# A change to a kernel

A Trainium2 kernel in raw Bass. Each change is traced through the code before it is run; then its result is given, and at the end why.

## The inputs

The reference program's inputs, by name, type and shape:

~~~text
x: float32 [128, 32, 128]
cond_1024: float32 [128, 128]
mask_BxSxSx11_ik0: int32 [128, 32, 32, 11]
L0_cond_W_self: float32 [128, 256]
L0_cond_b_self: float32 [128]
L0_cond_w_bias: float32 [11]
L0_cond_b_bias: float32 []
L0_cond_Wq: float32 [2, 128, 128]
L0_cond_bq: float32 [2, 128]
L0_cond_Wk: float32 [2, 128, 128]
L0_cond_bk: float32 [2, 128]
L0_cond_Wout: float32 [2, 16, 8, 128]
L0_cond_bout: float32 [2, 128]
L1_cond_Wqkv: float32 [128, 384]
L1_cond_Wproj: float32 [128, 128]
L1_cond_bproj: float32 [128]
L1_cond_W1: float32 [128, 512]
L1_cond_b1: float32 [512]
L1_cond_W2: float32 [512, 128]
L1_cond_b2: float32 [128]
L1_cond_g1: float32 [128]
L1_cond_be1: float32 [128]
L1_cond_g2: float32 [128]
L1_cond_be2: float32 [128]
L1_cond_Wada: float32 [128, 768]
L1_cond_bada: float32 [768]
L2_cond_ada_w: float32 [128, 768]
L2_cond_ada_b: float32 [768]
L2_cond_ssm_w1: float32 [128, 128]
L2_cond_ssm_b1: float32 [128]
L2_cond_ssm_w2: float32 [128, 128]
L2_cond_ssm_b2: float32 [128]
L2_cond_ff_w1: float32 [128, 256]
L2_cond_ff_b1: float32 [256]
L2_cond_ff_w2: float32 [256, 128]
L2_cond_ff_b2: float32 [128]
L3_cond_g1_w: float32 [128, 128]
L3_cond_g1_b: float32 [128]
L3_cond_b1_w: float32 [128, 128]
L3_cond_b1_b: float32 [128]
L3_cond_a1_w: float32 [128, 128]
L3_cond_a1_b: float32 [128]
L3_cond_g2_w: float32 [128, 128]
L3_cond_g2_b: float32 [128]
L3_cond_b2_w: float32 [128, 128]
L3_cond_b2_b: float32 [128]
L3_cond_a2_w: float32 [128, 128]
L3_cond_a2_b: float32 [128]
L3_cond_ln1_g: float32 [128]
L3_cond_ln1_b: float32 [128]
L3_cond_ln2_g: float32 [128]
L3_cond_ln2_b: float32 [128]
L3_cond_qkv_w: float32 [128, 384]
L3_cond_qkv_b: float32 [384]
L3_cond_proj_w: float32 [128, 128]
L3_cond_proj_b: float32 [128]
L3_cond_fc1_w: float32 [128, 512]
L3_cond_fc1_b: float32 [512]
L3_cond_fc2_w: float32 [512, 128]
L3_cond_fc2_b: float32 [128]
~~~

## The kernel

This version passes the check below.

~~~python
from contextlib import ExitStack
import numpy as np
import concourse.bass as bass
from concourse import mybir
F32 = mybir.dt.float32
BF16 = mybir.dt.bfloat16
I32 = mybir.dt.int32
ALU = mybir.AluOpType
ACT = mybir.ActivationFunctionType
AX_X = mybir.AxisListType.X
P = 128
B, S, D = 128, 32, 128
L = 11
NONGT = 20
H, HD = 16, 8
GH = 4
NG = H // GH
STREAMS = 2
T = 4
BT = P // S
NB = T * BT
C = T * P
NIT = B * S // (C * STREAMS)
VW = HD + 1
SCALE = float(HD) ** -0.5
NEG = 9000000000000000.0
CAUSAL = -float(2 ** 100)
PAIRS = 2
BLOCKS = [
    ("attn", 1, 0, None),
    ("mlp", 1, 4, "Gelu"),
    ("mlp", 2, 1, "Gelu"),
    ("mlp", 2, 2, "Gelu_apprx_tanh"),
    ("attn", 3, 0, None),
    ("mlp", 3, 4, "Gelu"),
]
NBLK = len(BLOCKS)
EPS = [1e-5, 1e-5, 1e-6, 1e-6, 1e-5, 1e-5]
VECTORS = [
    ("L0_cond_b_self", 1), ("L0_cond_bq", 2), ("L0_cond_bk", 2),
    ("L1_cond_bproj", 1), ("L1_cond_b1", 4), ("L1_cond_b2", 1), ("L1_cond_g1", 1), ("L1_cond_be1", 1),
    ("L1_cond_g2", 1), ("L1_cond_be2", 1), ("L1_cond_bada", 6),
    ("L2_cond_ada_b", 6), ("L2_cond_ssm_b1", 1), ("L2_cond_ssm_b2", 1), ("L2_cond_ff_b1", 2), ("L2_cond_ff_b2", 1),
    ("L3_cond_g1_b", 1), ("L3_cond_b1_b", 1), ("L3_cond_a1_b", 1), ("L3_cond_g2_b", 1), ("L3_cond_b2_b", 1),
    ("L3_cond_a2_b", 1), ("L3_cond_ln1_g", 1), ("L3_cond_ln1_b", 1), ("L3_cond_ln2_g", 1), ("L3_cond_ln2_b", 1),
    ("L3_cond_qkv_b", 3), ("L3_cond_proj_b", 1), ("L3_cond_fc1_b", 4), ("L3_cond_fc2_b", 1),
]
ROW = {}
NROWS = 0
for _name, _k in VECTORS:
    ROW[_name] = NROWS
    NROWS += _k
DIRECT = [
    ("L1_cond_Wqkv", 1, 384), ("L1_cond_Wproj", 1, 128), ("L1_cond_W1", 1, 512), ("L1_cond_W2", 4, 128),
    ("L2_cond_ssm_w1", 1, 128), ("L2_cond_ssm_w2", 1, 128), ("L2_cond_ff_w1", 1, 256), ("L2_cond_ff_w2", 2, 128),
    ("L3_cond_qkv_w", 1, 384), ("L3_cond_proj_w", 1, 128), ("L3_cond_fc1_w", 1, 512), ("L3_cond_fc2_w", 4, 128),
]
MODW = [("L1_cond_Wada", 6), ("L2_cond_ada_w", 6), ("L3_cond_g1_w", 1), ("L3_cond_b1_w", 1), ("L3_cond_a1_w", 1),
        ("L3_cond_g2_w", 1), ("L3_cond_b2_w", 1), ("L3_cond_a2_w", 1)]
ATTN_OF_BLOCK = {0: 2, 4: 3}
NATT = 4
def list_fills():
    names = ["xT", "qcT", "self"]
    for d in range(2):
        names += [f"q a{d}", f"k a{d}", f"v a{d}"]
    for d in range(2):
        names += [f"oA a{d}", f"oB a{d}"]
    names += ["self01", "self23"]
    for j, (kind, _, hidden, _) in enumerate(BLOCKS):
        names.append(f"xn{j}")
        if kind == "attn":
            a = ATTN_OF_BLOCK[j]
            names += [f"q a{a}", f"k a{a}", f"v a{a}", f"oA a{a}", f"oB a{a}", f"oT a{a}"]
        else:
            names += [f"h{j}.{u}" for u in range(hidden)]
        names += [f"y{j}", f"yT{j}"]
    return names
FILLS = list_fills()
NF = len(FILLS)
FILL = {name: n for n, name in enumerate(FILLS)}
assert NF % 2 == 0
HIDDEN_BEFORE = [sum(b[2] for b in BLOCKS[:j]) for j in range(NBLK + 1)]
NHID = HIDDEN_BEFORE[-1]
def list_stages():
    stages = [("graph_in", 0)]
    stages += [("qkv", 0), ("qkv", 1), ("scores", 0), ("softmax", 0), ("scores", 1), ("values", 0), ("softmax", 1),
               ("values", 1)]
    stages.append(("graph_out", 0))
    for j, (kind, *_rest) in enumerate(BLOCKS):
        stages += [("stats", j), ("norm", j), ("modulate", j)]
        if kind == "attn":
            a = ATTN_OF_BLOCK[j]
            stages += [("qkv", a), ("scores", a), ("softmax", a), ("values", a), ("project", j)]
        else:
            stages += [("hidden", j), ("down", j)]
        stages.append(("residual", j))
    stages.append(("store", 0))
    return stages
STAGES = list_stages()
LAG = 7
def order():
    out = []
    for n in range(len(STAGES) + LAG):
        if n < len(STAGES):
            out.append((*STAGES[n], 0))
        if n >= LAG:
            out.append((*STAGES[n - LAG], 1))
    return out
ORDER = order()
USES = [(a, s) for kind, a, s in ORDER if kind == "scores"]
SLOT = {use: n for n, use in enumerate(USES)}
assert USES[-1][0] == NATT - 1
NSLOT = len(SLOT)
def build(nc, t_in, out):
    with ExitStack() as ctx:
        def sb(name, shape, dt=F32):
            return ctx.enter_context(nc.sbuf_tensor(name, shape, dt))
        def sem(name):
            return ctx.enter_context(nc.semaphore(name))
        def per_stream(make, name, *args):
            return [make(f"{name}_{s}", *args) for s in range(STREAMS)]
        ident = sb("ident", [P, P])
        ident16 = sb("ident16", [P, P], BF16)
        col_i = sb("col_i", [P, P], I32)
        part_i = sb("part_i", [P, P], I32)
        col = sb("col", [P, P])
        part = sb("part", [P, P])
        part32 = sb("part32", [P, S])
        quad = sb("quad", [P, S])
        later = sb("later", [P, S])
        head_lo = sb("head_lo", [P, GH])
        head_hi = sb("head_hi", [P, GH])
        head_mask = sb("head_mask", [P, GH])
        seq_mask = sb("seq_mask", [P, BT])
        causal = sb("causal", [P, S], BF16)
        neg_half = sb("neg_half", [P, T])
        wait_slot = sb("wait_slot", [P, 1])
        zero_col = sb("zero_col", [P, 1])
        rows = sb("rows", [NROWS, D])
        cols = sb("cols", [P, NROWS])
        kb_head = sb("kb_head", [P, NATT, GH])
        qb_col = sb("qb_col", [P, NATT])
        wb = sb("wb", [P, L])
        bb = sb("bb", [P, 1])
        bout = sb("bout", [P, 2, D])
        bout_sum = sb("bout_sum", [P, D])
        w = {name: sb(f"w_{name}", [P, k, n]) for name, k, n in DIRECT}
        wT = sb("wT", [P, 8, D])
        cond_in = sb("cond_in", [P, D])
        condT = sb("condT", [P, B])
        siluT = sb("siluT", [P, B])
        sig = sb("sig", [P, B])
        mod = sb("mod", [P, 3 * NBLK, B])
        x_in = per_stream(sb, "x_in", [P, BT, D])
        q_in = per_stream(sb, "q_in", [P, BT, D])
        adj = per_stream(sb, "adj", [P, T * S, L], I32)
        u_sum = per_stream(sb, "u_sum", [P, T * S])
        c_sum = per_stream(sb, "c_sum", [P, T * S])
        edge = per_stream(sb, "edge", [P, 2, T, S])
        row_sum = per_stream(sb, "row_sum", [P, BT])
        row_flag = per_stream(sb, "row_flag", [P, BT])
        x = per_stream(sb, "x", [P, BT, D])
        xn = per_stream(sb, "xn", [P, BT, D])
        xm0 = per_stream(sb, "xm0", [P, C])
        xm = per_stream(sb, "xm", [P, C])
        xT = xm0
        sfT = xm
        stats = per_stream(sb, "stats", [P, T, 6])
        mv = per_stream(sb, "mv", [P, T, 2])
        veps = per_stream(sb, "veps", [P, T])
        rstd = per_stream(sb, "rstd", [P, T])
        mod_t = per_stream(sb, "mod_t", [P, 3 * NBLK, NB])
        mod_b = per_stream(sb, "mod_b", [P, 3 * NBLK, NB])
        qT = [per_stream(sb, f"qT{i}", [P, C]) for i in range(2)]
        kbd = [per_stream(sb, f"kbd{i}", [P, NB * GH * S]) for i in range(2)]
        v = [per_stream(sb, f"v{i}", [P, T, D]) for i in range(2)]
        vbd = [per_stream(sb, f"vbd{i}", [P, T * H, BT, VW]) for i in range(2)]
        prob_g = per_stream(sb, "prob_g", [P, NG, T * GH, S])
        prob = per_stream(sb, "prob", [P, NG, T * GH, S])
        probT = [[k[:].rearrange("p (g q n) -> p g q n", g=NG, n=S) for k in ks] for ks in kbd]
        adj_w = [q[:].rearrange("p g q m -> p (g q m)")[:, 0:T * S * L].rearrange("p (m l) -> p m l", l=L) for q in prob]
        mx = per_stream(sb, "mx", [P, NG, T * GH])
        recip = per_stream(sb, "recip", [P, 2, H // 2 * BT])
        o = [per_stream(sb, "o0", [P, BT, D]), xn]
        oT = per_stream(sb, "oT", [P, C])
        qcT = oT
        sfP = oT
        yT = [a[:].rearrange("p t f -> p (t f)") for a in v[0]]
        hT = [[prob[s][:, u].rearrange("p b m -> p (b m)") for u in range(4)] for s in range(STREAMS)]
        flat = [q[:] for q in kbd[0]]
        flat += [q[:].rearrange("p g b m -> p (g b m)") for q in prob]
        wmod, place = {}, {"L1_cond_Wada": (0, 0), "L2_cond_ada_w": (0, 6 * D)}
        for n_, (name_, _) in enumerate(MODW[2:]):
            place[name_] = (1, n_ * D)
        for name_, k_ in MODW:
            i_, at_ = place[name_]
            wmod[name_] = flat[i_][:, at_:at_ + k_ * D]
        raw = flat[2][:, 0:8 * D].rearrange("p (a i) -> p a i", a=8)
        sc1 = flat[3][:, 0:NBLK * B].rearrange("p (j b) -> p j b", j=NBLK)
        alpha = flat[3][:, NBLK * B:(NBLK + 2) * B].rearrange("p (j b) -> p j b", j=2)
        work = [[ctx.enter_context(nc.psum_tensor(f"work_{s}{i}", [P, C], F32)) for i in range(2)]
                for s in range(STREAMS)]
        score = ctx.enter_context(nc.psum_tensor("score", [P, NG, NB * S], F32))
        vec_loaded = sem("vec_loaded")
        bcast_loaded = sem("bcast_loaded")
        raw_loaded = sem("raw_loaded")
        wmod_loaded = sem("wmod_loaded")
        w_loaded = sem("w_loaded")
        const_step = sem("const_step")
        masks_step = sem("masks_step")
        ident16_ready = sem("ident16_ready")
        setup_filled = sem("setup_filled")
        cond_ready = sem("cond_ready")
        cols_ready = sem("cols_ready")
        sig_ready = sem("sig_ready")
        silu_ready = sem("silu_ready")
        wT_ready = sem("wT_ready")
        sc1_ready = sem("sc1_ready")
        alpha_ready = sem("alpha_ready")
        mod_ready = sem("mod_ready")
        x_loaded = per_stream(sem, "x_loaded")
        q_loaded = per_stream(sem, "q_loaded")
        adj_loaded = per_stream(sem, "adj_loaded")
        x_stored = per_stream(sem, "x_stored")
        filled = per_stream(sem, "filled")
        xT_ready = per_stream(sem, "xT_ready")
        qcT_ready = per_stream(sem, "qcT_ready")
        sf_ready = per_stream(sem, "sf_ready")
        q_ready = per_stream(sem, "q_ready")
        v_ready = per_stream(sem, "v_ready")
        kbd_ready = per_stream(sem, "kbd_ready")
        vbd_ready = per_stream(sem, "vbd_ready")
        exped = per_stream(sem, "exped")
        oT_ready = per_stream(sem, "oT_ready")
        h_ready = per_stream(sem, "h_ready")
        flag_ready = per_stream(sem, "flag_ready")
        rsum_ready = per_stream(sem, "rsum_ready")
        qm_ready = per_stream(sem, "qm_ready")
        adjw_ready = per_stream(sem, "adjw_ready")
        edge_step = per_stream(sem, "edge_step")
        edge_ready = per_stream(sem, "edge_ready")
        biased = per_stream(sem, "biased")
        maxed = per_stream(sem, "maxed")
        shifted = per_stream(sem, "shifted")
        turned = per_stream(sem, "turned")
        recip_ready = per_stream(sem, "recip_ready")
        o_ready = per_stream(sem, "o_ready")
        osum_step = per_stream(sem, "osum_step")
        out_step = per_stream(sem, "out_step")
        x_ready = per_stream(sem, "x_ready")
        stats_ready = per_stream(sem, "stats_ready")
        mv_ready = per_stream(sem, "mv_ready")
        veps_ready = per_stream(sem, "veps_ready")
        rstd_ready = per_stream(sem, "rstd_ready")
        xn_ready = per_stream(sem, "xn_ready")
        scaled = per_stream(sem, "scaled")
        xm_ready = per_stream(sem, "xm_ready")
        modc_ready = per_stream(sem, "modc_ready")
        y_ready = per_stream(sem, "y_ready")
        carrier = sem("carrier")
        scored = sem("scored")
        x_tok = t_in["x"].rearrange("(c t b) n f -> c t n b f", t=T, b=BT)
        out_tok = out.rearrange("(c t b) n f -> c t n b f", t=T, b=BT)
        adj_tok = t_in["mask_BxSxSx11_ik0"].rearrange("b n m l -> (b n) (m l)").rearrange(
            "(c t p) e -> c p t e", t=T, p=P)
        cond_tok = t_in["cond_1024"].rearrange("(c t b) f -> c t b f", t=T, b=BT)
        def vec(name, k=0):
            return cols[:, ROW[name] + k:ROW[name] + k + 1]
        def bank(s, name):
            return work[s][FILL[name] % 2]
        def count(it, per, k):
            return it * per + k
        def await_fill(eng, it, s, name):
            eng.wait_ge(filled[s], count(it, NF, FILL[name] + 1))
        def await_x(eng, it, s, k):
            eng.wait_ge(x_ready[s], count(it, NBLK + 1, k + 1))
        read_by = {"xT": (xT_ready, 1, 1), "qcT": (qcT_ready, 1, 1), "self": (sf_ready, 2, 2),
                   "self01": (out_step, 2, 1), "self23": (out_step, 2, 2)}
        for a_ in range(NATT):
            read_by[f"q a{a_}"] = (q_ready, NATT, a_ + 1)
            read_by[f"k a{a_}"] = (kbd_ready, NATT, a_ + 1)
            read_by[f"v a{a_}"] = (v_ready, NATT, a_ + 1)
            read_by[f"oA a{a_}"] = (o_ready, 2 * NATT, 2 * a_ + 1)
            read_by[f"oB a{a_}"] = (o_ready, 2 * NATT, 2 * a_ + 2)
        for j_, a_ in ATTN_OF_BLOCK.items():
            read_by[f"oT a{a_}"] = (oT_ready, 2, a_ - 1)
        for j_ in range(NBLK):
            read_by[f"xn{j_}"] = (scaled, NBLK, j_ + 1)
            read_by[f"y{j_}"] = (y_ready, NBLK, j_ + 1)
            read_by[f"yT{j_}"] = (x_ready, NBLK + 1, j_ + 3)
            for u_ in range(BLOCKS[j_][2]):
                read_by[f"h{j_}.{u_}"] = (h_ready, NHID, HIDDEN_BEFORE[j_] + u_ + 1)
        def await_bank(eng, it, s, name):
            n = FILL[name]
            if n < 2:
                await_x(eng, it, s, 0)
            else:
                signal, per, k = read_by[FILLS[n - 2]]
                eng.wait_ge(signal[s], count(it, per, k))
        def await_score_bank(eng, it, a, s, pair):
            n = SLOT[a, s]
            pa, ps = USES[n - 1]
            if n == 0:
                await_x(eng, it, ps, 0)
            elif pa < 2:
                eng.wait_ge(biased[ps], count(it, 2 * PAIRS, pa * PAIRS + pair + 1))
            else:
                eng.wait_ge(shifted[ps], count(it, NATT * PAIRS, pa * PAIRS + pair + 1))
        def await_pair(eng, it, a, s, pair):
            eng.wait_ge(scored, count(it, NSLOT * PAIRS, SLOT[a, s] * PAIRS + pair + 1))
        def q_weight(a):
            return {0: wT[:, 2, :], 1: wT[:, 3, :], 2: w["L1_cond_Wqkv"][:, 0, 0:D],
                    3: w["L3_cond_qkv_w"][:, 0, 0:D]}[a]
        def k_weight(a):
            return {0: wT[:, 4, :], 1: wT[:, 5, :], 2: w["L1_cond_Wqkv"][:, 0, D:2 * D],
                    3: w["L3_cond_qkv_w"][:, 0, D:2 * D]}[a]
        def v_weight(a):
            return {0: wT[:, 6, :], 1: wT[:, 7, :], 2: w["L1_cond_Wqkv"][:, 0, 2 * D:3 * D],
                    3: w["L3_cond_qkv_w"][:, 0, 2 * D:3 * D]}[a]
        def modw(j):
            layer, second = BLOCKS[j][1], j % 2
            if layer == 3:
                n = ("g2", "b2", "a2") if second else ("g1", "b1", "a1")
                return [wmod[f"L3_cond_{q}_w"] for q in n]
            m = wmod["L1_cond_Wada" if layer == 1 else "L2_cond_ada_w"]
            return [m[:, (3 * second + k) * D:(3 * second + k + 1) * D] for k in (1, 0, 2)]
        def modb(j):
            layer, second = BLOCKS[j][1], j % 2
            if layer == 3:
                n = ("g2", "b2", "a2") if second else ("g1", "b1", "a1")
                return [vec(f"L3_cond_{q}_b") for q in n]
            m = "L1_cond_bada" if layer == 1 else "L2_cond_ada_b"
            return [vec(m, 3 * second + k) for k in (1, 0, 2)]
        GAIN = {0: ("L1_cond_g1", "L1_cond_be1"), 1: ("L1_cond_g2", "L1_cond_be2"),
                4: ("L3_cond_ln1_g", "L3_cond_ln1_b"), 5: ("L3_cond_ln2_g", "L3_cond_ln2_b")}
        OUT_BIAS = ["L1_cond_bproj", "L1_cond_b2", "L2_cond_ssm_b2", "L2_cond_ff_b2", "L3_cond_proj_b",
                    "L3_cond_fc2_b"]
        HID_BIAS = [None, "L1_cond_b1", "L2_cond_ssm_b1", "L2_cond_ff_b1", None, "L3_cond_fc1_b"]
        UP = [None, "L1_cond_W1", "L2_cond_ssm_w1", "L2_cond_ff_w1", None, "L3_cond_fc1_w"]
        DOWN = [None, "L1_cond_W2", "L2_cond_ssm_w2", "L2_cond_ff_w2", None, "L3_cond_fc2_w"]
        PROJ = {0: "L1_cond_Wproj", 4: "L3_cond_proj_w"}
        SETUP_BANKS = [work[0][0], work[0][1], work[1][0], work[1][1], score[:, 0], score[:, 1],
                       score[:, 2], score[:, 3], work[0][0]]
        block = ctx.enter_context(nc.Block())
        @block.sync
        def _(sp):
            def load_inputs(c, s):
                for t in range(T):
                    sp.dma_start(x_in[s][S * t:S * t + S], x_tok[c, t]).then_inc(x_loaded[s], 16)
                for t in range(T):
                    src = cond_tok[c, t].unsqueeze(0).broadcast_to([S, BT, D])
                    sp.dma_start(q_in[s][S * t:S * t + S], src).then_inc(q_loaded[s], 16)
                sp.dma_start(adj[s][:].rearrange("p (t m) l -> p t (m l)", t=T), adj_tok[c]).then_inc(adj_loaded[s], 16)
            sp.dma_start(cond_in[:], t_in["cond_1024"]).then_inc(vec_loaded, 16)
            for name, k in VECTORS:
                src = t_in[name]
                if len(src.shape) == 2:
                    src = src.rearrange("a n -> (a n)")
                sp.dma_start(rows[ROW[name]:ROW[name] + k, :], src.rearrange("(k n) -> k n", k=k)).then_inc(vec_loaded, 16)
            sp.dma_start(raw[:, 0:2, :], t_in["L0_cond_W_self"].rearrange("f (a i) -> f a i", a=2)).then_inc(raw_loaded, 16)
            sp.dma_start(raw[:, 2:4, :], t_in["L0_cond_Wq"].rearrange("a f i -> f a i")).then_inc(raw_loaded, 16)
            sp.dma_start(raw[:, 4:6, :], t_in["L0_cond_Wk"].rearrange("a f i -> f a i")).then_inc(raw_loaded, 16)
            sp.dma_start(raw[:, 6:8, :], t_in["L0_cond_Wout"].rearrange("a h g f -> (h g) a f")).then_inc(raw_loaded, 16)
            for name, k in MODW:
                sp.dma_start(wmod[name], t_in[name]).then_inc(wmod_loaded, 16)
            for s in range(STREAMS):
                load_inputs(s, s)
            for name, k, n in DIRECT:
                sp.dma_start(w[name][:], t_in[name].rearrange("(k p) n -> p k n", p=P)).then_inc(w_loaded, 16)
            for s in range(STREAMS):
                sp.sem_inc(x_stored[s], 16 * T)
            with sp.Fori(0, NIT) as it:
                for kind, a, s in ORDER:
                    if kind == "stats" and a == 0:
                        await_x(sp, it, s, 1)
                        load_inputs((it * STREAMS + STREAMS + s) % (NIT * STREAMS), s)
                    if kind == "store":
                        await_x(sp, it, s, NBLK + 1)
                        for t in range(T):
                            sp.dma_start(out_tok[it * STREAMS + s, t], x[s][S * t:S * t + S]).then_inc(x_stored[s], 16)
            for s in range(STREAMS):
                sp.wait_ge(x_stored[s], 16 * T * (NIT + 1))
                sp.wait_ge(x_loaded[s], 16 * T * (NIT + 1))
                sp.wait_ge(q_loaded[s], 16 * T * (NIT + 1))
                sp.wait_ge(adj_loaded[s], 16 * (NIT + 1))
        @block.gpsimd
        def _(pool):
            pool.dma_start(wb[:], t_in["L0_cond_w_bias"].unsqueeze(0).broadcast_to([P, L])).then_inc(bcast_loaded, 16)
            pool.dma_start(bb[:], t_in["L0_cond_b_bias"].rearrange("(a b) -> a b", a=1).broadcast_to([P, 1])).then_inc(bcast_loaded, 16)
            pool.dma_start(bout[:].rearrange("p a f -> p (a f)"),
                           t_in["L0_cond_bout"].rearrange("a f -> (a f)").unsqueeze(0).broadcast_to([P, 2 * D])
                           ).then_inc(bcast_loaded, 16)
            pool.memset(ident[:], 0.0).then_inc(const_step, 1)
            pool.iota(col_i[:], [[1, P]], base=0, channel_multiplier=0).then_inc(const_step, 1)
            pool.iota(part_i[:], [[0, P]], base=0, channel_multiplier=1).then_inc(const_step, 1)
            pool.memset(neg_half[:], -0.5).then_inc(const_step, 1)
            pool.memset(zero_col[:], 0.0).then_inc(const_step, 1)
            pool.wait_ge(const_step, 1)
            pool.affine_select(out=ident[:], in_=ident[:], compare_op=ALU.not_equal, fill=1.0, base=0,
                               pattern=[[-1, P]], channel_multiplier=1).then_inc(const_step, 1)
            for s in range(STREAMS):
                pool.memset(prob_g[s][:], 0.0).then_inc(const_step, 1)
            pool.wait_ge(masks_step, 9)
            for vb in vbd[0] + vbd[1]:
                pool.tensor_copy(vb[:, :, :, HD], seq_mask[:].unsqueeze(1).broadcast_to([P, T * H, BT])
                                 ).then_inc(const_step, 1)
            pool.wait_ge(bcast_loaded, 16 * 3)
            pool.tensor_tensor(bout_sum[:], bout[:, 0], bout[:, 1], ALU.add).then_inc(const_step, 1)
            pool.wait_ge(sig_ready, 1)
            pool.tensor_tensor(siluT[:], condT[:], sig[:], ALU.mult).then_inc(silu_ready, 1)
            pool.wait_ge(const_step, 13)
            pool.wait_ge(mod_ready, NBLK)
            with pool.Fori(0, NIT) as it:
                for kind, a, s in ORDER:
                    if kind == "graph_in":
                        mine = mod[:, :, bass.ds(it * (STREAMS * NB) + s * NB, NB)]
                        pool.tensor_copy(mod_t[s][:], mine).then_inc(modc_ready[s], 1)
                        pool.wait_ge(modc_ready[s], count(it, 2, 1))
                        pool.sem_inc(carrier, 1)
                        pool.tensor_copy(mod_b[s][:].rearrange("p j (b t) -> p j b t", b=BT),
                                         mod_t[s][:].rearrange("p j (t b) -> p j b t", b=BT)).then_inc(modc_ready[s], 1)
                        pool.wait_ge(q_loaded[s], count(it, 16 * T, 16 * T))
                        pool.wait_ge(flag_ready[s], count(it, 1, 1))
                        pool.tensor_tensor(q_in[s][:], q_in[s][:], row_flag[s][:].unsqueeze(2).broadcast_to([P, BT, D]),
                                           ALU.mult).then_inc(qm_ready[s], 1)
                    if kind == "qkv":
                        pool.wait_ge(v_ready[s], count(it, NATT, a + 1))
                        pool.tensor_tensor(vbd[a % 2][s][:, :, :, 0:HD],
                                           v[a % 2][s][:].rearrange("p t (h d) -> p (t h) d", d=HD).unsqueeze(2).broadcast_to([P, T * H, BT, HD]),
                                           seq_mask[:].unsqueeze(1).unsqueeze(3).broadcast_to([P, T * H, BT, HD]),
                                           ALU.mult).then_inc(vbd_ready[s], 1)
                    if kind == "graph_out":
                        pool.wait_ge(o_ready[s], count(it, 2 * NATT, 4))
                        pool.tensor_tensor(o[0][s][:], o[0][s][:], o[1][s][:], ALU.add).then_inc(osum_step[s], 1)
                        pool.wait_ge(osum_step[s], count(it, 2, 1))
                        pool.tensor_tensor(o[0][s][:], o[0][s][:], bout_sum[:].unsqueeze(1).broadcast_to([P, BT, D]),
                                           ALU.add).then_inc(osum_step[s], 1)
                    if kind == "stats":
                        pool.wait_ge(veps_ready[s], count(it, NBLK, a + 1))
                        pool.tensor_tensor(rstd[s][:], veps[s][:], neg_half[:], ALU.pow).then_inc(rstd_ready[s], 1)
        @block.scalar
        def _(act):
            act.wait_ge(setup_filled, 1)
            act.activation(condT[:], SETUP_BANKS[0][:, 0:B], ACT.Copy).then_inc(cond_ready, 1)
            act.activation(sig[:], SETUP_BANKS[0][:, 0:B], ACT.Exp, scale=-1.0).then_inc(cond_ready, 1)
            act.activation(cols[:], SETUP_BANKS[0][:, B:B + NROWS], ACT.Copy).then_inc(cols_ready, 1)
            for g in range(2):
                act.wait_ge(setup_filled, 2 + g)
                act.activation(wT[:, 4 * g:4 * g + 4, :].rearrange("p a n -> p (a n)"), SETUP_BANKS[1 + g][:],
                               ACT.Copy).then_inc(wT_ready, 1)
            act.wait_ge(cols_ready, 1)
            for j in (4, 5):
                act.wait_ge(setup_filled, 4 + j)
                act.wait_ge(sc1_ready, 2 * j + 2)
                act.activation(alpha[:, j - 4], SETUP_BANKS[3 + j][:, 2 * B:3 * B], ACT.Tanh, bias=modb(j)[2]
                               ).then_inc(alpha_ready, 1)
            act.wait_ge(const_step, 13)
            act.wait_ge(masks_step, 18)
            with act.Fori(0, NIT) as it:
                for kind, a, s in ORDER:
                    if kind == "graph_in":
                        await_fill(act, it, s, "xT")
                        act.activation(xT[s][:], bank(s, "xT")[:], ACT.Copy).then_inc(xT_ready[s], 1)
                        await_fill(act, it, s, "qcT")
                        act.activation(qcT[s][:], bank(s, "qcT")[:], ACT.Copy).then_inc(qcT_ready[s], 1)
                        await_fill(act, it, s, "self")
                        act.activation(sfT[s][:], bank(s, "self")[:], ACT.Identity, bias=vec("L0_cond_b_self")
                                       ).then_inc(sf_ready[s], 1)
                        act.activation(sfP[s][:].rearrange("p (b t n) -> p b t n", b=BT, t=T),
                                       bank(s, "self")[:].rearrange("p (t b n) -> p b t n", b=BT, t=T),
                                       ACT.Identity, bias=vec("L0_cond_b_self")).then_inc(sf_ready[s], 1)
                    if kind == "qkv":
                        await_fill(act, it, s, f"q a{a}")
                        act.activation(qT[a % 2][s][:], bank(s, f"q a{a}")[:], ACT.Identity, scale=SCALE, bias=qb_col[:, a:a + 1]
                                       ).then_inc(q_ready[s], 1)
                        width = NONGT if a < 2 else S
                        await_fill(act, it, s, f"k a{a}")
                        keys = bank(s, f"k a{a}")[:].rearrange("p (b m) -> p b m", m=S)[:, :, 0:width]
                        blocks = kbd[a % 2][s][:, 0:NB * GH * width].rearrange("p (b h m) -> p b h m", h=GH, m=width)
                        for h in range(GH):
                            last = act.activation(blocks[:, :, h], keys, ACT.Identity, scale=head_mask[:, h:h + 1],
                                                  bias=kb_head[:, a, h:h + 1])
                        last.then_inc(kbd_ready[s], 1)
                        await_fill(act, it, s, f"v a{a}")
                        act.activation(v[a % 2][s][:].rearrange("p t f -> p (t f)"), bank(s, f"v a{a}")[:], ACT.Copy
                                       ).then_inc(v_ready[s], 1)
                    if kind == "softmax":
                        for pair in range(PAIRS):
                            act.wait_ge(shifted[s], count(it, NATT * PAIRS, a * PAIRS + pair + 1))
                            if a < 2:
                                e = prob_g[s][:, 2 * pair:2 * pair + 2, :, 0:NONGT].rearrange("p g q m -> p (g q) m")
                            else:
                                e = prob[s][:, 2 * pair:2 * pair + 2]
                            act.activation(e, e, ACT.Exp).then_inc(exped[s], 1)
                    if kind == "project":
                        att = ATTN_OF_BLOCK[a]
                        await_fill(act, it, s, f"oT a{att}")
                        act.activation(oT[s][:], bank(s, f"oT a{att}")[:], ACT.Identity,
                                       bias=zero_col[:] if att == 2 else vec("L3_cond_qkv_b", 2)).then_inc(oT_ready[s], 1)
                    if kind == "hidden":
                        for u in range(BLOCKS[a][2]):
                            await_fill(act, it, s, f"h{a}.{u}")
                            f = ACT.Gelu if BLOCKS[a][3] == "Gelu" else ACT.Gelu_apprx_tanh
                            act.activation(hT[s][u], bank(s, f"h{a}.{u}")[:], f, bias=vec(HID_BIAS[a], u)
                                           ).then_inc(h_ready[s], 1)
        @block.vector
        def _(dve):
            dve.wait_ge(const_step, 6)
            dve.tensor_copy(ident16[:], ident[:]).then_inc(ident16_ready, 1)
            dve.tensor_copy(col[:], col_i[:]).then_inc(masks_step, 1)
            dve.tensor_copy(part[:], part_i[:]).then_inc(masks_step, 1)
            dve.wait_ge(masks_step, 2)
            dve.transpose(part32[:], col[:, 0:S]).then_inc(masks_step, 1)
            dve.wait_ge(masks_step, 3)
            dve.tensor_tensor(quad[:], part[:, 0:S], part32[:], ALU.subtract).then_inc(masks_step, 1)
            head8 = col[:, 0:S].rearrange("p (h d) -> p h d", d=HD)[:, :, 0]
            dve.tensor_tensor(head_lo[:], part32[:, 0:GH], head8, ALU.subtract).then_inc(masks_step, 1)
            dve.wait_ge(masks_step, 5)
            dve.tensor_scalar(head_hi[:], head_lo[:], float(HD), None, ALU.is_lt).then_inc(masks_step, 1)
            dve.tensor_scalar(head_mask[:], head_lo[:], 0.0, None, ALU.is_ge).then_inc(masks_step, 1)
            dve.wait_ge(masks_step, 7)
            dve.tensor_tensor(head_mask[:], head_mask[:], head_hi[:], ALU.mult).then_inc(masks_step, 1)
            dve.tensor_tensor(seq_mask[:], col[:, 0:P].rearrange("p (b n) -> p b n", n=S)[:, :, 0], quad[:, 0:BT],
                              ALU.is_equal).then_inc(masks_step, 1)
            dve.tensor_tensor(later[:], col[:, 0:S], part32[:], ALU.is_gt).then_inc(masks_step, 1)
            dve.wait_ge(masks_step, 10)
            dve.tensor_scalar(causal[:], later[:], CAUSAL, None, ALU.mult).then_inc(masks_step, 1)
            dve.wait_ge(cond_ready, 2)
            dve.tensor_scalar(sig[:], sig[:], 1.0, None, ALU.add).then_inc(cond_ready, 1)
            dve.wait_ge(cond_ready, 3)
            dve.reciprocal(sig[:], sig[:]).then_inc(sig_ready, 1)
            dve.wait_ge(cols_ready, 1)
            dve.tensor_scalar(qb_col[:, 0:2], cols[:, ROW["L0_cond_bq"]:ROW["L0_cond_bq"] + 2], SCALE, None, ALU.mult
                              ).then_inc(masks_step, 1)
            dve.tensor_scalar(qb_col[:, 3:4], vec("L3_cond_qkv_b", 0), SCALE, None, ALU.mult).then_inc(masks_step, 1)
            dve.memset(qb_col[:, 2:3], 0.0).then_inc(masks_step, 1)
            dve.memset(kb_head[:, 2], 0.0).then_inc(masks_step, 1)
            for a, kb in ((0, vec("L0_cond_bk", 0)), (1, vec("L0_cond_bk", 1)), (3, vec("L3_cond_qkv_b", 1))):
                dve.tensor_scalar(kb_head[:, a], head_mask[:], kb, None, ALU.mult).then_inc(masks_step, 1)
            for j in range(NBLK):
                ps = SETUP_BANKS[3 + j]
                sc_b, sh_b, gt_b = modb(j)
                dve.wait_ge(setup_filled, 4 + j)
                scale, shift, gate = mod[:, 3 * j], mod[:, 3 * j + 1], mod[:, 3 * j + 2]
                if j in GAIN:
                    g, be = (vec(n) for n in GAIN[j])
                    dve.tensor_scalar(sc1[:, j], ps[:, 0:B], sc_b, 1.0, ALU.add, ALU.add).then_inc(sc1_ready, 1)
                    dve.tensor_scalar(shift, ps[:, B:2 * B], sh_b, None, ALU.add).then_inc(sc1_ready, 1)
                else:
                    dve.tensor_scalar(scale, ps[:, 0:B], sc_b, 1.0, ALU.add, ALU.add).then_inc(sc1_ready, 1)
                    dve.tensor_scalar(shift, ps[:, B:2 * B], sh_b, None, ALU.add).then_inc(sc1_ready, 1)
                dve.wait_ge(sc1_ready, 2 * j + 2)
                if BLOCKS[j][1] < 3:
                    last = dve.tensor_scalar(gate, ps[:, 2 * B:3 * B], gt_b, None, ALU.add)
                else:
                    dve.wait_ge(alpha_ready, j - 3)
                    last = dve.tensor_scalar(gate, alpha[:, j - 4], 0.1, None, ALU.mult)
                if j in GAIN:
                    dve.tensor_scalar(scale, sc1[:, j], g, None, ALU.mult)
                    last = dve.scalar_tensor_tensor(out=shift, in0=sc1[:, j], scalar=be, in1=shift, op0=ALU.mult, op1=ALU.add)
                last.then_inc(mod_ready, 1)
            for s in range(STREAMS):
                dve.memset(mx[s][:], 0.0).then_inc(x_ready[s], 1)
            with dve.Fori(0, NIT) as it:
                def chain(sem_, per, k):
                    dve.wait_ge(sem_, count(it, per, k))
                for kind, a, s in ORDER:
                    if kind == "graph_in":
                        dve.wait_ge(x_loaded[s], count(it, 16 * T, 16 * T))
                        dve.tensor_reduce(row_sum[s][:], x_in[s][:], AX_X, ALU.add).then_inc(rsum_ready[s], 1)
                        chain(rsum_ready[s], 1, 1)
                        dve.tensor_scalar(row_flag[s][:], row_sum[s][:], 0.0, None, ALU.not_equal).then_inc(flag_ready[s], 1)
                        dve.wait_ge(bcast_loaded, 16 * 3)
                        dve.wait_ge(adj_loaded[s], count(it, 16, 16))
                        dve.tensor_tensor(adj_w[s][:], adj[s][:], wb[:].unsqueeze(1).broadcast_to([P, T * S, L]),
                                          ALU.mult).then_inc(adjw_ready[s], 1)
                        dve.tensor_reduce(c_sum[s][:], adj[s][:], AX_X, ALU.add).then_inc(edge_step[s], 1)
                        dve.wait_ge(adjw_ready[s], count(it, 1, 1))
                        dve.tensor_reduce(u_sum[s][:], adj_w[s][:], AX_X, ALU.add).then_inc(edge_step[s], 1)
                        chain(edge_step[s], 4, 1)
                        dve.tensor_scalar(c_sum[s][:], c_sum[s][:], 0.0, NEG, ALU.is_gt, ALU.mult).then_inc(edge_step[s], 1)
                        chain(edge_step[s], 4, 2)
                        dve.tensor_scalar(u_sum[s][:], u_sum[s][:], bb[:], None, ALU.add).then_inc(edge_step[s], 1)
                        chain(edge_step[s], 4, 4)
                        dve.scalar_tensor_tensor(out=edge[s][:, 0].rearrange("p t m -> p (t m)"), in0=c_sum[s][:], scalar=-NEG,
                                                 in1=u_sum[s][:], op0=ALU.add, op1=ALU.add).then_inc(edge_ready[s], 1)
                        chain(edge_ready[s], 2, 1)
                        dve.transpose(edge[s][:, 1].rearrange("p t m -> p (t m)"), edge[s][:, 0].rearrange("p t m -> p (t m)")
                                      ).then_inc(edge_ready[s], 1)
                    if kind == "softmax":
                        step = a * PAIRS
                        n = NATT * PAIRS
                        if a < 2:
                            pg = prob_g[s]
                            if a == 0:
                                chain(edge_ready[s], 2, 2)
                            src = [pg[:, 2 * q:2 * q + 2, :, 0:NONGT].rearrange("p g q m -> p (g q) m") for q in range(PAIRS)]
                            dst = src
                        else:
                            src = [score[:, 2 * q:2 * q + 2].rearrange("p g (q m) -> p (g q) m", m=S) for q in range(PAIRS)]
                            dst = [prob[s][:, 2 * q:2 * q + 2].rearrange("p g q m -> p (g q) m") for q in range(PAIRS)]
                        width = NONGT if a < 2 else S
                        for pair in range(PAIRS):
                            await_pair(dve, it, a, s, pair)
                            if a < 2:
                                for g in (2 * pair, 2 * pair + 1):
                                    last = dve.tensor_tensor(
                                        pg[:, g, :, 0:NONGT].rearrange("p (t h) m -> p t h m", t=T),
                                        score[:, g, 0:T * GH * NONGT].rearrange("p (t h m) -> p t h m", t=T, m=NONGT),
                                        edge[s][:, a, :, 0:NONGT].unsqueeze(2).broadcast_to([P, T, GH, NONGT]), ALU.add)
                                last.then_inc(biased[s], 1)
                                chain(biased[s], 2 * PAIRS, PAIRS * a + pair + 1)
                            dve.tensor_reduce(mx[s][:, 2 * pair:2 * pair + 2].rearrange("p g q -> p (g q)"), src[pair], AX_X,
                                              ALU.max).then_inc(maxed[s], 1)
                            chain(maxed[s], n, step + pair + 1)
                            m = mx[s][:, 2 * pair:2 * pair + 2].rearrange("p g q -> p (g q)").unsqueeze(2)
                            dve.tensor_tensor(dst[pair], src[pair], m.broadcast_to([P, 2 * NB, width]), ALU.subtract
                                              ).then_inc(shifted[s], 1)
                        pr = prob_g[s] if a < 2 else prob[s]
                        for pair in range(PAIRS):
                            dve.wait_ge(exped[s], count(it, n, step + pair + 1))
                            dve.transpose(probT[a % 2][s][:, 2 * pair:2 * pair + 2].rearrange("p g q n -> p (g q n)"),
                                          pr[:, 2 * pair:2 * pair + 2].rearrange("p g q n -> p (g q n)")
                                          ).then_inc(turned[s], 1)
                    if kind == "values":
                        dst = o[a] if a < 2 else o[0]
                        hh = H // 2
                        halves = [bank(s, f"o{c} a{a}")[:, 0:hh * BT * VW].rearrange("p (h b c) -> p h b c", b=BT, c=VW)
                                  for c in "AB"]
                        for i, c in enumerate("AB"):
                            await_fill(dve, it, s, f"o{c} a{a}")
                            dve.reciprocal(recip[s][:, i].rearrange("p (h b) -> p h b", b=BT), halves[i][:, :, :, HD]
                                           ).then_inc(recip_ready[s], 1)
                            chain(recip_ready[s], 2 * NATT, 2 * a + i + 1)
                            dve.tensor_tensor(dst[s][:, :, hh * HD * i:hh * HD * (i + 1)].rearrange("p b (h d) -> p h b d", d=HD),
                                              halves[i][:, :, :, 0:HD],
                                              recip[s][:, i].rearrange("p (h b) -> p h b", b=BT).unsqueeze(3).broadcast_to([P, hh, BT, HD]),
                                              ALU.mult).then_inc(o_ready[s], 1)
                    if kind == "graph_out":
                        dve.wait_ge(osum_step[s], count(it, 2, 2))
                        dve.wait_ge(x_stored[s], count(it, 16 * T, 16 * T))
                        for i, name in enumerate(("self01", "self23")):
                            await_fill(dve, it, s, name)
                            dve.tensor_tensor(o[1][s][:, 2 * i:2 * i + 2], bank(s, name)[:, 0:2 * D].rearrange("p (t f) -> p t f", f=D),
                                              o[0][s][:, 2 * i:2 * i + 2], ALU.add).then_inc(out_step[s], 1)
                        chain(out_step[s], 2, 2)
                        dve.scalar_tensor_tensor(out=x[s][:].rearrange("p t f -> p (t f)"), in0=o[1][s][:].rearrange("p t f -> p (t f)"),
                                                 scalar=0.0, in1=x_in[s][:].rearrange("p t f -> p (t f)"), op0=ALU.max,
                                                 op1=ALU.add).then_inc(x_ready[s], 1)
                    if kind == "stats":
                        await_x(dve, it, s, a + 1)
                        for t in range(T):
                            dve.bn_stats(stats[s][:, t], x[s][:, t]).then_inc(stats_ready[s], 1)
                        chain(stats_ready[s], T * NBLK, T * a + T)
                        dve.memset(wait_slot[:], 0.0)
                        for t in range(T):
                            dve.bn_aggr(mv[s][:, t], stats[s][:, t]).then_inc(mv_ready[s], 1)
                        chain(mv_ready[s], T * NBLK, T * a + T)
                        dve.tensor_scalar(veps[s][:], mv[s][:, :, 1], EPS[a], None, ALU.add).then_inc(veps_ready[s], 1)
                    if kind == "norm":
                        dve.wait_ge(rstd_ready[s], count(it, NBLK, a + 1))
                        for t in range(T):
                            last = dve.tensor_scalar(xn[s][:, t], x[s][:, t], mv[s][:, t, 0:1], rstd[s][:, t:t + 1],
                                                     ALU.subtract, ALU.mult)
                            last.then_inc(xn_ready[s], 1)
                    if kind == "modulate":
                        if a == 0:
                            dve.wait_ge(modc_ready[s], count(it, 2, 2))
                        m = mod_t[s] if BLOCKS[a][0] == "attn" else mod_b[s]
                        await_fill(dve, it, s, f"xn{a}")
                        ps = bank(s, f"xn{a}")[:].rearrange("p (b n) -> p b n", n=S)
                        dve.tensor_tensor(xm0[s][:].rearrange("p (b n) -> p b n", n=S), ps,
                                          m[:, 3 * a].unsqueeze(2).broadcast_to([P, NB, S]), ALU.mult).then_inc(scaled[s], 1)
                        chain(scaled[s], NBLK, a + 1)
                        dve.tensor_tensor(xm[s][:].rearrange("p (b n) -> p b n", n=S), xm0[s][:].rearrange("p (b n) -> p b n", n=S),
                                          m[:, 3 * a + 1].unsqueeze(2).broadcast_to([P, NB, S]), ALU.add).then_inc(xm_ready[s], 1)
                    if kind in ("project", "down"):
                        await_fill(dve, it, s, f"y{a}")
                        dve.scalar_tensor_tensor(out=yT[s].rearrange("p (b n) -> p b n", n=S),
                                                 in0=bank(s, f"y{a}")[:].rearrange("p (b n) -> p b n", n=S),
                                                 scalar=vec(OUT_BIAS[a]), in1=mod_b[s][:, 3 * a + 2].unsqueeze(2).broadcast_to([P, NB, S]),
                                                 op0=ALU.add, op1=ALU.mult).then_inc(y_ready[s], 1)
                    if kind == "residual":
                        await_fill(dve, it, s, f"yT{a}")
                        dve.tensor_tensor(x[s][:].rearrange("p t f -> p (t f)"), bank(s, f"yT{a}")[:],
                                          x[s][:].rearrange("p t f -> p (t f)"), ALU.add).then_inc(x_ready[s], 1)
        @block.tensor
        def _(pe):
            pe.wait_ge(const_step, 6)
            pe.wait_ge(vec_loaded, 16 * (len(VECTORS) + 1))
            pe.transpose(SETUP_BANKS[0][:, 0:B], cond_in[:], ident[:])
            pe.transpose(SETUP_BANKS[0][:, B:B + NROWS], rows[:], ident[0:NROWS, 0:NROWS]).then_inc(setup_filled, 1)
            pe.wait_ge(raw_loaded, 16 * 4)
            for g in range(2):
                for k in range(4):
                    last = pe.transpose(SETUP_BANKS[1 + g][:, k * D:(k + 1) * D], raw[:, 4 * g + k], ident[:])
                last.then_inc(setup_filled, 1)
            pe.wait_ge(wmod_loaded, 16 * len(MODW))
            pe.wait_ge(silu_ready, 1)
            pe.wait_ge(cols_ready, 1)
            for j in range(NBLK):
                for k, wk in enumerate(modw(j)):
                    last = pe.matmul(SETUP_BANKS[3 + j][:, k * B:(k + 1) * B], wk, siluT[:] if BLOCKS[j][1] < 3 else condT[:],
                                     start=True, stop=True)
                last.then_inc(setup_filled, 1)
            pe.wait_ge(w_loaded, 16 * len(DIRECT))
            pe.wait_ge(wT_ready, 2)
            pe.wait_ge(ident16_ready, 1)
            pe.wait_ge(masks_step, 14)
            pe.wait_ge(mod_ready, NBLK)
            pe.wait_ge(const_step, 13)
            with pe.Fori(0, NIT) as it:
                def to_features(s, name, src, by_tiles):
                    ps = bank(s, name)[:].rearrange("p (t b n) -> p b t n" if by_tiles else "p (b t n) -> p b t n", t=T, n=S)
                    for b in range(BT):
                        last = pe.transpose(ps[:, b], src[:, b], ident[:])
                    last.then_inc(filled[s], 1)
                def to_tokens(s, name, src, first, n):
                    for b in range(n):
                        last = pe.transpose(bank(s, name)[:, b * D:(b + 1) * D], src[:, (first + b) * P:(first + b + 1) * P],
                                            ident[:])
                    last.then_inc(filled[s], 1)
                for kind, a, s in ORDER:
                    if kind == "graph_in":
                        pe.wait_ge(x_loaded[s], count(it, 16 * T, 16 * T))
                        await_bank(pe, it, s, "xT")
                        to_features(s, "xT", x_in[s], True)
                        await_bank(pe, it, s, "qcT")
                        pe.wait_ge(qm_ready[s], count(it, 1, 1))
                        to_features(s, "qcT", q_in[s], True)
                        await_bank(pe, it, s, "self")
                        pe.wait_ge(xT_ready[s], count(it, 1, 1))
                        pe.matmul(bank(s, "self")[:], wT[:, 0], xT[s][:], start=True, stop=False)
                        pe.wait_ge(qcT_ready[s], count(it, 1, 1))
                        pe.matmul(bank(s, "self")[:], wT[:, 1], qcT[s][:], start=False, stop=True).then_inc(filled[s], 1)
                    if kind == "qkv":
                        if a < 2:
                            pe.wait_ge(sf_ready[s], count(it, 2, 1))
                        else:
                            pe.wait_ge(xm_ready[s], count(it, NBLK, 1 if a == 2 else 5))
                        src = sfT[s] if a < 2 else xm[s]
                        await_bank(pe, it, s, f"q a{a}")
                        pe.matmul(bank(s, f"q a{a}")[:], q_weight(a), src[:], start=True, stop=True).then_inc(filled[s], 1)
                        await_bank(pe, it, s, f"k a{a}")
                        pe.matmul(bank(s, f"k a{a}")[:], k_weight(a), src[:], start=True, stop=True).then_inc(filled[s], 1)
                        await_bank(pe, it, s, f"v a{a}")
                        for t in range(T):
                            last = pe.matmul(bank(s, f"v a{a}")[:, t * D:(t + 1) * D], src[:, t * P:(t + 1) * P], v_weight(a),
                                             start=True, stop=True)
                        last.then_inc(filled[s], 1)
                    if kind == "scores":
                        width = NONGT if a < 2 else S
                        pe.wait_ge(q_ready[s], count(it, NATT, a + 1))
                        pe.wait_ge(kbd_ready[s], count(it, NATT, a + 1))
                        for pair in range(PAIRS):
                            await_score_bank(pe, it, a, s, pair)
                            for g in (2 * pair, 2 * pair + 1):
                                if a == 2:
                                    pe.matmul(score[:, g], ident16[:], causal[:].unsqueeze(1).broadcast_to([P, NB, S]),
                                              start=True, stop=False, skip_group_check=True)
                            pe.sem_inc(carrier, 1)
                            cw = GH * width
                            for t in range(T):
                                for b in range(BT):
                                    q = t * BT + b
                                    for g in (2 * pair, 2 * pair + 1):
                                        last = pe.matmul(score[S * b:S * b + S, g, t * cw:(t + 1) * cw],
                                                         qT[a % 2][s][32 * g:32 * g + 32, q * S:(q + 1) * S],
                                                         kbd[a % 2][s][32 * g:32 * g + 32, q * cw:(q + 1) * cw],
                                                         start=(a != 2), stop=True, skip_group_check=(a == 2),
                                                         tile_position=(32 * g, S * b))
                            last.then_inc(scored, 1)
                    if kind == "values":
                        pe.wait_ge(vbd_ready[s], count(it, NATT, a + 1))
                        for pair, c in enumerate("AB"):
                            await_bank(pe, it, s, f"o{c} a{a}")
                            pe.wait_ge(turned[s], count(it, NATT * PAIRS, a * PAIRS + pair + 1))
                            ps = bank(s, f"o{c} a{a}")
                            for h in range(2 * GH):
                                g, hg = 2 * pair + h // GH, h % GH
                                for t in range(T):
                                    last = pe.matmul(ps[S * t:S * t + S, h * BT * VW:(h + 1) * BT * VW],
                                                     probT[a % 2][s][:, g, t * GH + hg],
                                                     vbd[a % 2][s][:, t * H + 2 * GH * pair + h].rearrange("p b c -> p (b c)"),
                                                     start=True, stop=True)
                            last.then_inc(filled[s], 1)
                    if kind == "graph_out":
                        for i, name in enumerate(("self01", "self23")):
                            await_bank(pe, it, s, name)
                            pe.wait_ge(sf_ready[s], count(it, 2, 2))
                            to_tokens(s, name, sfP[s], 2 * i, 2)
                    if kind == "norm":
                        await_bank(pe, it, s, f"xn{a}")
                        pe.wait_ge(xn_ready[s], count(it, T * NBLK, T * a + T))
                        to_features(s, f"xn{a}", xn[s], BLOCKS[a][0] == "attn")
                    if kind == "project":
                        att = ATTN_OF_BLOCK[a]
                        await_bank(pe, it, s, f"oT a{att}")
                        pe.wait_ge(o_ready[s], count(it, 2 * NATT, 2 * att + 2))
                        to_features(s, f"oT a{att}", o[0][s], False)
                        await_bank(pe, it, s, f"y{a}")
                        pe.wait_ge(oT_ready[s], count(it, 2, att - 1))
                        pe.matmul(bank(s, f"y{a}")[:], w[PROJ[a]][:, 0], oT[s][:], start=True, stop=True).then_inc(filled[s], 1)
                    if kind == "hidden":
                        pe.wait_ge(xm_ready[s], count(it, NBLK, a + 1))
                        for u in range(BLOCKS[a][2]):
                            await_bank(pe, it, s, f"h{a}.{u}")
                            pe.matmul(bank(s, f"h{a}.{u}")[:], w[UP[a]][:, 0, u * D:(u + 1) * D], xm[s][:], start=True, stop=True
                                      ).then_inc(filled[s], 1)
                    if kind == "down":
                        await_bank(pe, it, s, f"y{a}")
                        nh = BLOCKS[a][2]
                        for u in range(nh):
                            pe.wait_ge(h_ready[s], count(it, NHID, HIDDEN_BEFORE[a] + u + 1))
                            last = pe.matmul(bank(s, f"y{a}")[:], w[DOWN[a]][:, u], hT[s][u], start=(u == 0), stop=(u == nh - 1))
                        last.then_inc(filled[s], 1)
                    if kind == "residual":
                        await_bank(pe, it, s, f"yT{a}")
                        pe.wait_ge(y_ready[s], count(it, NBLK, a + 1))
                        to_tokens(s, f"yT{a}", yT[s], 0, BT)
def kernel(**inputs):
    import numpy as _np
    import concourse.bacc as _bacc
    from concourse import mybir as _mybir
    from concourse.bass_utils import run_bass_kernel_spmd as _run
    nc = _bacc.Bacc("TRN2", target_bir_lowering=False, num_devices=1)
    arrays, args = {}, {}
    for name, value in inputs.items():
        a = _np.ascontiguousarray(value)
        if name == "L0_cond_b_bias":
            a = a.reshape(1)
        arrays[f"in_{name}"] = a
        args[name] = nc.dram_tensor(f"in_{name}", a.shape, _mybir.dt.from_np(a.dtype), kind="ExternalInput").ap()
    out = nc.dram_tensor("out_x", (B, S, D), _mybir.dt.float32, kind="ExternalOutput").ap()
    build(nc, args, out)
    r = _run(nc, [arrays], core_ids=[0])
    return r.results[0]["out_x"]
~~~

## The check

Each version is built for the chip and then run in the instruction-level simulator with its race detector on. The run must end, and the outputs must be finite and agree with the reference within bounds. A version can fail by a data race, a semaphore race, a deadlock, NaN or inf, wrong values, a read of memory that it has not written, or a refusal by the build. The simulator fills memory that was never written with NaN and refuses most reads of bytes that still belong to an earlier tile. The race detector takes semaphore waits and drains, with what follows from them, as order. Queue order serves between TensorE's matmuls and transposes, except in the row-tile case below; on another engine it does not order a compute instruction's write after an earlier compute instruction's read, whatever the distance. It also counts as data races, when nothing orders them, two engines on one PSUM bank and 32-partition quadrant, reads included; two matmuls from different row tiles of one tiling mode into one bank and quadrant; and two Pool instructions in which different Q7 cores both read or both write the same 16 partitions, the cores being counted from each operand's start partition. A wait on an engine's compute instruction covers its earlier compute instructions. Most reads of SBUF or PSUM bytes last written under another tensor's name are refused, padding included.

## Change 1, to the kernel above

~~~diff
--- before.py
+++ after.py
@@ -97,7 +97,7 @@
     stages.append(("store", 0))
     return stages
 STAGES = list_stages()
-LAG = 7
+LAG = 8
 def order():
     out = []
     for n in range(len(STAGES) + LAG):
~~~

### Trace

1. There is one hunk: `LAG = 7` becomes `LAG = 8`. It alters `order()`, hence `ORDER`, `USES` and `SLOT`, and so the interleaving of the two streams on the TensorE, VectorE, ScalarE and Pool queues. No buffer, shape or semaphore is renamed or resized. `FILLS` and `STAGES` do not depend on it.

2. Stage numbers from `list_stages()`: graph_in 0, qkv0 1, qkv1 2, scores0 3, softmax0 4, scores1 5, values0 6, softmax1 7, values1 8, graph_out 9, stats0 10, norm0 11, modulate0 12, qkv2 13, scores2 14, softmax2 15, values2 16. The second attention block has scores3 at 41, and store is 52, so there are 53 stages. `out.append((*STAGES[n - LAG], 1))` now puts stream 1's stage k at trip k + 8, after stream 0's stage of the same trip. Trip 0 holds only graph_in s0, trip 8 holds values1 s0 then graph_in s1, and the last trip, 60, holds store s1.

3. Does the order of `USES` change? Stream 0 scores fall at trips 3, 5, 14, 41. Stream 1 scores fall at 11, 13, 22, 49, formerly 10, 12, 21, 48. Sorted: (0,0), (1,0), (0,1), (1,1), (2,0), (2,1), (3,0), (3,1). This is the same list as before, so `SLOT` is unchanged and `assert USES[-1][0] == NATT - 1` holds.

4. Early score-bank uses, iteration 0. (0,0) waits for `x_ready[1]` at 1, which the setup memset gives. (1,0) waits for `biased[0]` at 1 and 2, from softmax0 s0 at trip 4. (0,1) at trip 11 waits for `biased[0]` at 3 and 4, from softmax1 s0 at trip 7. (1,1) at trip 13 waits for `biased[1]` at 1 and 2, from softmax0 s1 at trip 12. Each producer comes in an earlier trip, and these waits are met.

5. Use (2,0) is at trip 14, with n = 4 and previous use (1,1), so `pa` = 1 and `ps` = 1. TensorE runs `eng.wait_ge(biased[ps], count(it, 2 * PAIRS, pa * PAIRS + pair + 1))`, which for pair 0 is `biased[1] >= 3`. At that point softmax0 s1 has brought `biased[1]` to 2. Values 3 and 4 come only from `last.then_inc(biased[s], 1)` in softmax1 s1, stage 7, at trip 15. Can VectorE get there while TensorE stands at trip 14?

6. VectorE's trip 14 holds nothing for scores2 s0, then values0 s1 (stage 6). That branch starts with `await_fill(dve, it, s, f"o{c} a{a}")` for oA a0 of stream 1. Its fill comes from TensorE's own values0 s1 branch, `last.then_inc(filled[s], 1)`. In TensorE's trip 14 that branch follows scores2 s0. Could another fill satisfy the count? `FILL["oA a0"]` is 9: xT, qcT, self, then six q/k/v fills come first, so the wait is for `filled[1] >= 10`. Graph_in s1 gives three fills and qkv0 and qkv1 s1 give six, for a total of 9. The wait stays unmet.

7. The cycle is then: TensorE at scores2 s0 needs `biased[1]` = 3; VectorE must first leave values0 s1, which needs `filled[1]` = 10; TensorE raises that only after scores2 s0. ScalarE, Pool and sync increment neither semaphore. Each engine's instruction stream holds its waits in program order, so no later branch gets past.

8. A second link closes the same loop. Even past values0 s1, VectorE meets softmax2 s0 at trip 15 before softmax1 s1. There `await_pair` asks for `scored` at 4 * 2 + 1 = 9. The four earlier uses leave it at 8, and the ninth belongs to the stuck scores2 s0.

9. Was this cycle present with 7? Then values0 s1 stood at trip 13 on both engines and softmax1 s1 at trip 14, before VectorE's softmax2 s0 at trip 15. TensorE waited in trip 14 while VectorE passed through softmax1 s1 without needing anything later. The one extra trip creates both links.

10. Could a race appear earlier? Within a stream the waits and instruction order are unchanged, and `work` banks and nearly all loop buffers are per stream. The shared `score` banks keep their use order and the waits of step 4. `wait_slot` is written only by VectorE. No earlier fault follows from these lines.

11. Weighing: the stop in steps 5 to 7 is met in iteration 0 on every schedule, before any store. The forecast is a deadlock.

Verdict before the run: it deadlocks (chance of passing: 2 in 100).

### Result

The version deadlocked.

~~~text
DeadlockException: Deadlock detected!
simulate(): machine quiescent with 17 timeline(s) still parked — deadlock:
  core 0 I-1007: parked on SemWait { wait: SyncWait { sync_type: semaphore, id: 126, ant_name: Some("filled_1"), wait_mode: sem_ge_reg, wait_value: None, wait_reg: Some("DVE_tmp_864") }, receive_overhead_ns: 7 }
  core 0 I-2129: parked on SemWait { wait: SyncWait { sync_type: semaphore, id: 160, ant_name: Some("biased_1"), wait_mode: sem_ge_reg, wait_value: None, wait_reg: Some("PE_tmp_1970") }, receive_overhead_ns: 29 }
  core 0 I-3234: parked on SemWait { wait: SyncWait { sync_type: semaphore, id: 176, ant_name: Some("x_ready_1"), wait_mode: sem_ge_reg, wait_value: None, wait_reg: Some("SP_tmp_134") }, receive_overhead_ns: 0 }
  core 0 I-395: parked on SemWait { wait: SyncWait { sync_type: semaphore, id: 170, ant_name: Some("o_ready_1"), wait_mode: sem_ge_reg, wait_value: None, wait_reg: Some("Pool_tmp_374") }, receive_overhead_ns: 35 }
[cut]
~~~

## Trying a fix

Steps 5 to 8 found it: PE's `biased_1` wait is the one of scores2 for stream 0, DVE's `filled_1` wait that of values0 for stream 1. Softmax1 must precede values0, with a wait on `turned` guarding `prob_g`; moving stream 1 first within each trip would restore lag 7.

~~~diff
--- before.py
+++ after.py
@@ -84,5 +84,5 @@
 def list_stages():
     stages = [("graph_in", 0)]
-    stages += [("qkv", 0), ("qkv", 1), ("scores", 0), ("softmax", 0), ("scores", 1), ("values", 0), ("softmax", 1),
+    stages += [("qkv", 0), ("qkv", 1), ("scores", 0), ("softmax", 0), ("scores", 1), ("softmax", 1), ("values", 0),
                ("values", 1)]
     stages.append(("graph_out", 0))
@@ -595,4 +595,6 @@
                             if a == 0:
                                 chain(edge_ready[s], 2, 2)
+                            else:
+                                chain(turned[s], n, PAIRS)
                             src = [pg[:, 2 * q:2 * q + 2, :, 0:NONGT].rearrange("p g q m -> p (g q) m") for q in range(PAIRS)]
                             dst = src
~~~

Softmax1 of stream 1 moves to trip 14, needs only scores from trip 13, and raises `biased[1]` to 4 before VectorE needs a later fill. Fill and score-use orders stay. The new risk is `prob_g` being overwritten before softmax0's transposes have read it; the wait for `turned` at 2 orders that, and orders increments 3 and 4 after the ones that values0 counts. The other reuse waits still hold, so a pass is likely. Chance of passing: 91 in 100.

The patched version passed the check.

The run confirms that with `LAG = 8` kept, the new stage order and the `turned` wait together end the deadlock without a reported race; neither hunk was tested alone, and no chip ran it. It cures the fault, giving up values0 between scores1 and softmax1. "must precede" is too strong: by the code, an empty stage before scores2 would also serve. "needs only scores" is false: softmax1 also waits for `turned` and `exped`.

## Why change 1 failed

The rule comes from the code: each engine meets its waits in `ORDER`, so a bank's release must not need work queued behind the wait for that bank. With lag 7, TensorE filled for values0 s1 one trip before it stood at scores2 s0. A chip would hang too, since the hang-debugging page of the Trainium skill lists unsatisfiable semaphore waits as a cause of hangs (not run there).

The trace in hindsight. The forecast was right, and steps 5 to 7 decided it. Step 1 is wrong to say that `USES` and `SLOT` alter: step 3 rightly finds both unchanged, and only `ORDER` differs. Step 8's second link is sound but lies behind the first and was not reached. The patched version removes both links: softmax1 s1 now stands in trip 14, before values0 s1 and before softmax2 s0, both in trip 15. Step 9 correctly names what protected the value 7.

To carry over. When the lag between two interleaved streams changes, list the uses of each shared bank by trip, and check for every bank wait that the releasing engine reaches its increment without needing anything queued after that wait on the waiting engine. An unchanged order of uses is not enough. When a stage is moved to cure this, check which buffer reuse its old place ordered.
